# A change to a kernel

A Trainium2 kernel in raw Bass. Each change is traced through the code before it is run; then its result is given, and at the end why.

## The inputs

From the reference program:

~~~python
kernel_name = 'mk_prb_d2_jaxref_r8_f9c1cd'
~~~

The reference program's inputs, by name, type and shape:

~~~text
L0_attn_x: float32 [32, 256, 128]
L0_attn_Wq: float32 [128, 128]
L0_attn_bq: float32 [128]
L0_attn_Wdown: float32 [128, 32]
L0_attn_bdown: float32 [32]
L0_attn_Wup: float32 [32, 256]
L0_attn_bup: float32 [256]
L0_attn_Wout: float32 [128, 128]
L0_attn_bout: float32 [128]
L0_ffn_W_gate: float32 [128, 8]
L0_ffn_W_in: float32 [8, 128, 512]
L0_ffn_b_in: float32 [8, 512]
L0_ffn_W_out: float32 [8, 512, 128]
L0_ffn_b_out: float32 [8, 128]
L1_attn_W_in: float32 [128, 384]
L1_attn_b_in: float32 [384]
L1_attn_k0: float32 [1, 128, 128]
L1_attn_k1: float32 [1, 128, 128]
L1_attn_gamma: float32 [128]
L1_attn_beta: float32 [128]
L1_attn_W_out: float32 [128, 128]
L1_attn_b_out: float32 [128]
L1_ffn_gate_w: float32 [8, 128]
L1_ffn_w1: float32 [8, 128, 512]
L1_ffn_b1: float32 [8, 512]
L1_ffn_w2: float32 [8, 512, 128]
L1_ffn_b2: float32 [8, 128]
~~~

## The kernel

This version passes the check below. Parts that the changes do not touch are left out, as marked.

~~~python
import concourse.bass as bass
from concourse import mybir
from contextlib import ExitStack
P = 128
BATCH, TIME, D = 32, 256, 128
BLKS = TIME // P
NT = BATCH * BLKS
H, DH = 16, 8
LAT = 32
E, HID = 8, 512
MK = HID // P
FT = 256
# ... lines 13 to 15 left out
DR = D + 2
# ... lines 17 to 20 left out
SCALE = float(DH) ** -0.5
EPS = 1e-5
BIG = 3.0e38
C_ID, C_TRI, C_R8, C_THR, C_IOTA = 0, P, 2 * P, 2 * P + E, 2 * P + E + NT * P // FT
C_END = C_IOTA + NFL + 2
NTHR = NT * P // FT
W_Q, W_G0, W_O0, W_IN1, W_G1, W_O1, W_GAM, W_BET, W_END = 0, 128, 136, 264, 648, 656, 784, 785, 786
R_END = 1024
B_QKV, B_O0, B_IN1, B_O1, B_END = 0, 3 * D, 4 * D, 7 * D, 8 * D
WCAT = HID + MK * D + MK
NPAIR = NT // 2
NG = NT // 4
OWN = 11
T_FIRST = 10
QKV_APART = T_FIRST + 2
def tiles_of(b):
# ... lines 37 to 43 stand in the diff
    fp32, bf16, i32, u32 = mybir.dt.float32, mybir.dt.bfloat16, mybir.dt.int32, mybir.dt.uint32
    ALU, ACT, AX = mybir.AluOpType, mybir.ActivationFunctionType, mybir.AxisListType
    ds = bass.ds
    ctx = ExitStack()
    with ctx:
        def sb(name, shape, dt=fp32):
            return ctx.enter_context(nc.sbuf_tensor(name, shape, dt))
        def sem(name):
            return ctx.enter_context(nc.semaphore(name))
        def dram(name, shape, dt=fp32):
            return nc.dram_tensor(name, shape, dt, kind="Internal").ap()
        sorted_x = [dram(f"sorted_x{n}", (NFILL * FILL * P, DR)) for n in range(2)]
        y_d = [dram(f"y_tok{n}", (2 * TOKS + FILL * P, D)) for n in range(2)]
        xt_d = dram("xt_d", (NG, P, 4 * P))
        bo3_d = [dram(f"bo3_{n}", (3, E * D), bf16) for n in range(2)]
        b3_d = dram("b3_d", (3, B_END), bf16)
        res_d = dram("res_d", (P, NT * D))
        X = sb("X", [P, NT, D])
        XN = sb("XN", [P, NT, DR])
        BG = sb("BG", [P, 16384])
        FF = sb("FF", [P, 8736])
# ... lines 65 to 74 left out
        xg = sb("xg", [P, 2, 4 * P])
# ... lines 76 to 79 left out
        rstd = sb("rstd", [P, 2, NT])
        shift = sb("shift", [P, 2, NT])
# ... lines 82 to 105 left out
        OT = BG[:, 15456:15712]
        Y0 = BG[:, 0:8192].rearrange("p (s c n) -> p s c n", s=4, c=8)
        xT0 = BG[:, 0:4096].rearrange("p (s n) -> p s n", s=8)
        biasf = BG[0:E, 8192:8576]
        biasr = BG[0:E, 8576:8960]
        bias3 = BG[0:E, 8960:9536].bitcast(bf16).rearrange("p (i n) -> p i n", i=3)
        kvf = BG[0:1, 9536:9792]
        kvr = BG[0:1, 9792:10048]
        kv3 = BG[0:1, 10048:10432].bitcast(bf16).rearrange("p (i n) -> p i n", i=3)
        inf = BG[0:1, 10432:10816]
        inr = BG[0:1, 10816:11200]
        in3 = BG[0:1, 11200:11776].bitcast(bf16).rearrange("p (i n) -> p i n", i=3)
        V = BG[:, 0:8192]
        X1 = BG[:, 8192:16384]
        R = X1.rearrange("p (j d) -> p j d", d=D)
        X2 = X[:, :, :].rearrange("p j d -> p (j d)")
# ... lines 122 to 133 stand in the diff
        pat = TPB[:, 3072:3072 + FILL * DR]
        rts = [[a[:, i * 512:(i + 1) * 512].rearrange("p (j e) -> p j e", e=E) for i in range(7)] for a in (FF, TPB)]
        rcmps = [a[:, 3072:3072 + NFL * E] for a in (FF, TPB)]
        patr = pat.rearrange("p (r d) -> p r d", r=FILL)
        tp = [a.rearrange("p (c n) -> p c n", c=8) for a in (TPB[:, 0:2048], TPB[:, 2048:4096], FF[:, 5664:7712])]
        ps = [ctx.enter_context(nc.psum_tensor(f"ps{i}", [P, 512], fp32)) for i in range(8)]
        psH = ps[0:4]
        psT, psY, psQ, psA = ps[4:8]
        psC = [psQ, psA]
        psS = [psH[2], psH[3]]
        psO = [psH[2], psH[3], psQ, psA]
        psV = [psT, psY, psH[0], psH[1]]
        psP = psA
        s_x = [sem(f"x_loaded{i}") for i in range(4)]
        s_cst = sem("weights_loaded")
        s_w3 = sem("kv_weights_loaded")
# ... lines 150 to 170 left out
        s_shift = sem("shift_ready")
        s_tr = sem("xn_transposed")
        s_xt = sem("xT_ready")
        s_gate = sem("gate_logits")
        s_xtst = [sem(f"xT_stored{i}") for i in range(8)]
        s_ex = sem("gate_exp")
        s_rin = sem("route_exp_in")
        s_tot = sem("route_totals")
        s_rank = sem("route_counts_in")
        s_rows = sem("row_indices_ready")
        s_route = sem("routed")
        s_sc = sem("rows_scattered")
        s_w = [sem(f"expert_tile_loaded{i}") for i in range(4)]
        s_xs = [sem(f"rows_loaded{i}") for i in range(4)]
        s_XT = sem("rows_transposed")
        s_xsT = sem("xsT_ready")
        s_H = sem("hidden_psum")
        s_gelu = sem("hidden_ready")
# ... lines 189 to 195 stand in the diff
        s_pp = sem("pool_product_halves")
        s_own = sem("vector_products_ready")
        s_S = sem("scores_psum")
        s_sub = sem("scores_ready")
        s_exp = sem("probs_ready")
        s_pv = sem("values_weighted")
        s_on = sem("heads_ready")
        s_ot = sem("heads_transposed")
        s_otsb = sem("headsT_ready")
# ... lines 205 to 213 stand in the diff
        s_pev = sem("projection_ready")
        s_gps = sem("second_gate_psum")
        s_gev = sem("second_gate_ready")
        s_tp = [sem(f"toeplitz_loaded{i}") for i in range(3)]
        s_cmm = sem("conv_psum")
        s_cev = sem("conv_ready")
        s_cg = sem("conv_gathered")
        s_ctr = sem("conv_transposed")
        s_cT = sem("convT_ready")
        s_ops = sem("conv_out_psum")
        s_oev = sem("conv_out_added")
        s_out = sem("out_stored")
        block = ctx.enter_context(nc.Block())
        x_v = x.rearrange("b (k p) d -> p k b d", p=P)
        out_v = out.rearrange("b (k p) d -> p k b d", p=P)
        sx_v = [t[0:NF * FT, :].rearrange("(f p r) d -> f p (r d)", p=P, r=FR) for t in sorted_x]
        fill_v = [t.rearrange("(c p r) d -> c p (r d)", p=P, r=FILL) for t in sorted_x]
# ... lines 231 to 236 stand in the diff
            if n > 0:
                eng.wait_ge(s, n)
        def qk_product(eng, b, t, h0=0, n=H):
            q = qkv[:, b % 4, t, h0 * DH:(h0 + n) * DH].rearrange("p (h e) -> p h e", h=n)
            k = qkv[:, b % 4, t, D:2 * D].rearrange("p (g e) -> p g e", g=H)
            o = t * 2048 + h0 * D
            return eng.tensor_tensor(
                prod[:, b % 2, o:o + n * D].rearrange("p (h g e) -> p h g e", h=n, g=H),
                q[:, :, None, :].to_broadcast([P, n, H, DH]), k[:, None, :, :].to_broadcast([P, n, H, DH]), ALU.mult)
        @block.sync
        def _(sp):
            for c in range(4):
                k, b0 = c // 2, (c % 2) * 16
                sp.dma_start(X[:, c * 16:(c + 1) * 16, :], x_v[:, k, b0:b0 + 16, :]).then_inc(s_x[c], 16)
            xt_pairs = xt_d.rearrange("g p (h n) -> g h p n", h=2)
            def fill(layer, c):
                sp.dma_start(fill_v[layer][c, :, :], pat).then_inc(s_zf[layer], 16)
            def load_xp(m):
                wait(sp, s_qps, 2 * (m - 4) + 2)
                sp.dma_start(xp[:, m % 4, :], xt_pairs[m // 2, m % 2, :, :]).then_inc(s_xp[m % 4], 16)
            sp.wait_ge(s_pat, 1)
            for c in range(NFILL - NG):
                fill(0, c)
            for g in range(NG):
                sp.wait_ge(s_xt, g + 1)
                sp.dma_start(xt_d[g, :, :], xT0[:, g % 8, :]).then_inc(s_xtst[g % 8], 16)
                fill(0, NFILL - NG + g)
                if g == 1:
                    for s in range(2):
                        sp.wait_ge(s_xtst[s], 16)
                    for m in range(4):
                        load_xp(m)
            for s in range(8):
                sp.wait_ge(s_xtst[s], 16 * (NG // 8))
            def load_rows(layer, f):
                G = layer * NF + f
                sp.dma_start(xs[:, G % 4, :, :].rearrange("p r n -> p (r n)"), sx_v[layer][f, :, :])\
                    .then_inc(s_xs[G % 4], 16)
            def load_weights(layer, f):
                G = layer * NF + f
                e = sp.value_load(eid[0:1, f:f + 1], min_val=0, max_val=E - 1)
                sp.dma_start(wc[:, G % 4, :], moe[layer][ds(e, 1), :, :].rearrange("a p n -> p (a n)"))\
                    .then_inc(s_w[G % 4], 16)
                sp.dma_start(bo[0:3, G % 4, :], bo3_d[layer][:, ds(e * D, D)]).then_inc(s_w[G % 4], 16)
            def first_tiles(layer):
                sp.wait_ge(s_route, layer + 1)
                for f in range(4):
                    load_weights(layer, f)
                sp.wait_ge(s_sc, 16 * 2 * NT * (layer + 1))
                for f in range(4):
                    load_rows(layer, f)
            def tile_ahead(layer, f):
                sp.wait_ge(s_yev, layer * NF + f - 3)
                load_rows(layer, f)
                load_weights(layer, f)
            def store_out(i):
                sp.wait_ge(s_oev, 2 * i + 2)
                sp.wait_ge(s_comb, 8 + i + 1)
                k, b0 = i // 4, (i % 4) * 8
                sp.dma_start(out_v[:, k, b0:b0 + 8, :], R[:, 8 * i:8 * i + 8, :]).then_inc(s_out, 16)
            def load_outputs(layer):
                for s in range(4):
# ... lines 299 to 311 stand in the diff
            for m in range(4, T_FIRST + 4):
                load_xp(m)
                for c in range(2 * (m - 4), min(2 * (m - 4) + 2, NFILL)):
                    fill(1, c)
            first_tiles(0)
            for b in range(T_FIRST, LAST_STEP + 1):
                if b + 4 < NPAIR:
                    load_xp(b + 4)
                for f in tiles_of(b):
                    if f + 4 < NF:
                        tile_ahead(0, f + 4)
            load_outputs(0)
            for i in range(8):
                sp.wait_ge(s_comb, i + 1)
                sp.dma_start(res_d[:, i * 1024:(i + 1) * 1024], X2[:, i * 1024:(i + 1) * 1024]).then_inc(s_resst, 16)
            def conv_matrices(cv):
                for n in range(D // 8):
                    N = 16 * cv + n
                    wait(sp, s_cmm, N - 2)
                    if N == 2:
                        sp.wait_ge(s_gps, NG)
                    src = bass.AP(kpad[cv].tensor, n * (8 * 3 * TAPS) + cv, [[1, P], [3 * TAPS, 8], [1, 2 * P]])
                    sp.dma_start(tp[N % 3], src).then_inc(s_tp[N % 3], 16)
            sp.wait_ge(s_zf[1], 16 * NFILL)
            sp.wait_ge(s_route, 2)
            conv_matrices(0)
            conv_matrices(1)
            sp.wait_ge(s_cev, 16)
            first_tiles(1)
            for f in range(4, NF):
                if f == 8:
                    sp.wait_ge(s_resst, 16 * 8)
                if 8 <= f < 16:
                    i = f - 8
                    sp.dma_start(X1[:, i * 1024:(i + 1) * 1024], res_d[:, i * 1024:(i + 1) * 1024]).then_inc(s_resld, 16)
# ... lines 347 to 350 left out
            sp.wait_ge(s_out, 16 * 8)
            for n in range(2):
                sp.wait_ge(s_zf[n], 16 * NFILL)
        @block.gpsimd
        def _(pool):
            psteps = [0]
            def plink(ins):
                psteps[0] += 1
                ins.then_inc(s_pst, 1)
                pool.wait_ge(s_pst, psteps[0])
            plink(pool.memset(pat, 0.0))
# ... lines 362 to 364 left out
            def split(dst, src, left):
                plink(pool.tensor_copy(dst[:, 0, :], src))
                plink(pool.tensor_tensor(left, src, dst[:, 0, :], ALU.subtract))
                plink(pool.tensor_copy(dst[:, 1, :], left))
                plink(pool.tensor_tensor(left, left, dst[:, 1, :], ALU.subtract))
                plink(pool.tensor_copy(dst[:, 2, :], left))
# ... lines 371 to 388 left out
            pool.wait_ge(s_b3xst, 16)
            pool.dma_start(b3[0:3, B_IN1:B_O1], b3_d[:, B_IN1:B_O1]).then_inc(s_b3x, 16)
            def beside_tensor_engine(layer, n):
                if layer == 0:
                    if n >= 14 and n % 6 == 2:
                        b, half = divmod((n - 14) // 6, 2)
                        if half:
                            wait(pool, s_pv, b)
                        else:
                            pool.wait_ge(s_own, b + 2)
                elif n < 34:
                    if n >= 6 and n % 4 == 2:
                        pool.wait_ge(s_pps, min(14 + n // 2, NT // 2))
                elif n >= 40 and n % 6 == 4:
                    pool.wait_ge(s_cmm, min((n - 40) // 3 + 1, 2 * D // 8))
            def scatter(layer):
# ... lines 405 to 411 stand in the diff
                    plink(pool.tensor_copy(XN[:, :, D].bitcast(u32), tags[:, k, :]))
                    for j in range(NT):
                        beside_tensor_engine(layer, k * NT + j)
                        pool.indirect_dma_start(
                            sorted_x[layer], bass.IndirectOffsetOnAxis(ap=idx[:, k, j:j + 1], axis=0),
                            XN[:, j, :], None).then_inc(s_sc, 16)
            def scatter_outputs(layer, f):
                G = layer * NF + f
                pool.wait_ge(s_yev, G + 1)
                for r in range(FR):
                    pool.indirect_dma_start(
                        y_d[layer], bass.IndirectOffsetOnAxis(ap=yidx[:, G % 4, r:r + 1], axis=0),
                        ys[:, G % 4, r * D:(r + 1) * D], None).then_inc(s_ysc[G % 4], 16)
            scatter(0)
            for b in range(OWN - 1, LAST_STEP + 1):
                late = [f - 3 for f in tiles_of(b) if f >= 3]
                if b + 1 < NPAIR:
                    pool.wait_ge(s_qkv, 2 * (b + 1) + 2)
                    pool.wait_ge(s_sub, b + 1)
                    for t in range(2):
                        qk_product(pool, b + 1, t).then_inc(s_pp, 1)
                for f in late:
# ... lines 434 to 442 stand in the diff
            act.dma_start(rws, rows).then_inc(s_cst, 16)
            act.dma_start(biasf[:, 0:D], rows.rearrange("a (r d) -> (a r) d", d=D)).then_inc(s_bf, 16)
            act.dma_start(cst[:, :], consts).then_inc(s_cst, 16)
            act.dma_start(w1s[:, :], w128).then_inc(s_cst, 16)
            for layer in range(2):
                act.dma_start(biasf[:, (1 + layer) * D:(2 + layer) * D], bout_d[layer]).then_inc(s_bf, 16)
            def copy_xT(layer, g):
                G = layer * NG + g
                act.wait_ge(s_tr, G + 1)
                if layer == 0:
                    wait(act, s_gate, G - 7)
                    wait(act, s_xtst[g % 8], 16 * (g // 8))
                    act.copy(xT0[:, g % 8, :], psH[g % 2][:, :]).then_inc(s_xt, 1)
                else:
                    act.copy(HT[:, g, :], psH[g % 4][:, :]).then_inc(s_xt, 1)
            def std_dev(n, j0, j1, norms):
                act.wait_ge(s_var, n)
                act.activation(sdev[:, 0:norms, j0:j1], var[:, 0:norms, j0:j1], ACT.Sqrt).then_inc(s_rstd, 1)
            def rows_T(layer, f):
                G = layer * NF + f
                act.wait_ge(s_XT, G + 1)
                wait(act, s_H, 2 * (G - 2) + 2)
                act.copy(xsT[:, G % 2, :], psT[:, 0:FT]).then_inc(s_xsT, 1)
            def gelus(layer, f):
                G = layer * NF + f
                wait(act, s_Y, G - 1)
# ... lines 469 to 474 left out
            def expert_evac(layer, f):
                G = layer * NF + f
                act.wait_ge(s_Y, G + 1)
                wait(act, s_ysc[G % 4], 32 * (G // 4))
# ... lines 479 to 483 left out
            def evac_qkv(m, t):
                bank = qkv_bank(m, t)
                act.wait_ge(s_qps, 2 * m + t + 1)
                if t == 0:
                    wait(act, s_pv, m - 3)
                if m < OWN:
                    if t == 0:
                        wait(act, s_own, m - 1)
                    for dst, c in ((psH[m % 2][:, t * D:(t + 1) * D], 0), (qkv[:, m % 4, t, D:2 * D], D)):
                        act.copy(dst.rearrange("p (e h) -> p e h", e=DH),
# ... lines 494 to 497 left out
            def pair_heads(b):
                act.wait_ge(s_ot, b + 1)
                wait(act, s_ao, b)
                act.copy(OT, psQ[:, 0:256]).then_inc(s_otsb, 1)
            def pair_exp(b):
                act.wait_ge(s_sub, b + 1)
                wait(act, s_pv, b)
                act.activation(psP[:, :], S[:, b % 2, :], ACT.Exp, scale=SCALE).then_inc(s_exp, 1)
            std_dev(1, *FIRST[0], 1)
            std_dev(2, *FIRST[1], 1)
            for g in range(8):
                copy_xT(0, g)
            std_dev(3, *FIRST[2], 1)
            for g in range(8, 12):
                copy_xT(0, g)
            std_dev(4, *FIRST[3], 1)
            for g in range(12, NG):
                copy_xT(0, g)
# ... lines 516 to 523 left out
            for b in range(LAST_STEP + 1):
# ... lines 525 to 528 left out
                for c in range(max(len(tiles), 3)):
                    if c < len(tiles):
                        gelus(0, tiles[c])
                    if c == 0 and 3 <= b < NPAIR + 3:
                        pair_heads(b - 3)
                    if c == 2 and b + 2 < NPAIR:
                        evac_qkv(b + 2, 0)
                    if c == (1 if b < T_FIRST else 2) and b < NPAIR:
                        pair_exp(b)
                    if c < len(tiles) and tiles[c] > 0:
                        expert_evac(0, tiles[c] - 1)
                    if c < len(tiles) and tiles[c] + 2 < NF:
                        rows_T(0, tiles[c] + 2)
                    if c < len(tiles) and tiles[c] == NF - 1:
                        expert_evac(0, NF - 1)
                    if c == 2 and b + 2 < NPAIR:
# ... lines 545 to 567 stand in the diff
            act.wait_ge(s_xt, 2 * NG)
            reverse(0)
            reverse(1)
            act.wait_ge(s_rin, 2)
# ... lines 572 to 578 stand in the diff
            for u in range(NT // 2):
                act.wait_ge(s_pps, u + 1)
                act.copy(VX1j[:, 2 * u:2 * u + 2, :], psV[u % 4][:, :].rearrange("p (j n) -> p j n", j=2))\
                    .then_inc(s_pev, 1)
                if u % 2 == 1 and u // 2 + 2 < NG:
                    reverse(u // 2 + 2)
            rows_T(1, 0)
            rows_T(1, 1)
            for f in range(NF):
                gelus(1, f)
                if f > 0:
                    expert_evac(1, f - 1)
                if f + 2 < NF:
                    rows_T(1, f + 2)
            expert_evac(1, NF - 1)
            def out_T(g):
                act.wait_ge(s_ctr, g + 1)
                wait(act, s_ops, g - 1)
                act.copy(xT[:, g % 2, :], psH[g % 2][:, :]).then_inc(s_cT, 1)
            for g in range(NG):
                out_T(g)
        @block.tensor
        def _(pe):
# ... lines 602 to 618 left out
            def transposes_and_gates(layer, wg):
                if layer == 1:
                    pe.wait_ge(s_xup, NPAIR)
                    pe.wait_ge(s_qkv, 2 * NPAIR)
                    pe.wait_ge(s_gelu, NF)
                    pe.wait_ge(s_yev, NF)
                def gates(g):
                    pe.wait_ge(s_xt, NG * layer + g + 1)
                    if layer == 0 and g == 12:
                        pe.wait_ge(s_inf, 1)
                    for k in range(4):
                        j = 4 * g + k
                        bank, c0 = (psQ, j * E) if j < 48 else (psA, (j - 48) * E)
                        n = min(P, 512 - c0)
                        src = xT0[:, g % 8, :] if layer == 0 else HT[:, g, :]
                        t = pe.matmul(bank[:, c0:c0 + n], src[:, k * P:(k + 1) * P],
                                      w1s[:, wg:wg + n], start=True, stop=True)
                    t.then_inc(s_gate, 1)
                for g in range(NG):
                    if layer == 0:
                        bank = psH[g % 2]
                        pe.wait_ge(s_xn, g + 1)
# ... lines 641 to 647 stand in the diff
                        t = pe.transpose(bank[:, k * P:(k + 1) * P], src, ident)
                    t.then_inc(s_tr, 1)
                    if g > 0:
                        gates(g - 1)
                gates(NG - 1)
            def route_counts(layer):
                pe.wait_ge(s_rank, layer + 1)
                pe.matmul(psA[:, 0:E], tri, small[:, 0, :], start=True, stop=True)
                pe.matmul(psA[:, E:2 * E], ones[:, :], small[:, 0, :], start=True, stop=True).then_inc(s_tot, 1)
            def rows_X(layer, f):
                G = layer * NF + f
                pe.wait_ge(s_xs[G % 4], 16 * (G // 4 + 1))
                wait(pe, s_xsT, G)
                for r in range(FR):
                    t = pe.transpose(psT[:, r * P:(r + 1) * P], xs[:, G % 4, r, 0:D], ident)
                t.then_inc(s_XT, 1)
            def hidden(layer, f):
# ... lines 665 to 667 left out
                wait(pe, s_gelu, G - 1)
# ... lines 669 to 675 left out
            def expert_out(layer, f):
                G = layer * NF + f
                pe.wait_ge(s_gelu, G + 1)
                wait(pe, s_yev, G)
# ... lines 680 to 687 left out
            def heads_T(b):
                pe.wait_ge(s_on, b + 1)
                pe.wait_ge(s_qkv, 2 * min(b + 5, NPAIR))
                wait(pe, s_xup, b)
# ... lines 692 to 702 left out
            def sum_products(b):
                pe.wait_ge(s_own, b + 1)
                wait(pe, s_sub, b - 1)
# ... lines 706 to 710 left out
            def qkv_tile(m, t):
# ... lines 712 to 714 left out
                if m < QKV_APART:
                    wait(pe, s_qkv, 2 * m - 1 + t)
                else:
                    pe.wait_ge(s_qkv, 2 * m + t)
                    if t == 0:
                        wait(pe, s_xup, m - 4)
# ... lines 721 to 732 left out
            for b in range(LAST_STEP + 1):
# ... lines 734 to 737 left out
                for c in range(max(len(tiles), 3)):
                    if c == 1 and 3 <= b < NPAIR + 3:
# ... lines 740 to 746 left out
                    if c == 0 and 3 <= b < NPAIR + 3:
                        heads_T(b - 3)
                    if c == 2 and b + 2 < NPAIR:
# ... lines 750 to 754 left out
                    if c == 2 and b + 2 < NPAIR:
                        qkv_tile(b + 2, 1)
            transposes_and_gates(1, W_G1)
            def project(u):
                wait(pe, s_pev, u - 3)
# ... lines 760 to 770 left out
            def project_gate2(g):
                wait(pe, s_gev, g - 1)
# ... lines 773 to 781 left out
            for u in range(NT // 2):
# ... lines 783 to 785 left out
                if u >= NT // 2 - NG + 2:
                    project_gate2(u - (NT // 2 - NG + 2))
            for g in range(NG - 2, NG):
                project_gate2(g)
            pe.wait_ge(s_pev, NT // 2)
            def convolution(cv):
                diag = P if cv == 0 else 0
                for n in range(D // 8):
                    N = 16 * cv + n
                    pe.wait_ge(s_tp[N % 3], 16 * (N // 3 + 1))
                    wait(pe, s_cev, N - 1)
# ... lines 797 to 817 left out
            def out_tiles_T(g):
                pe.wait_ge(s_cg, g + 1)
                wait(pe, s_cT, g - 1)
                for k in range(4):
                    t = pe.transpose(psH[g % 2][:, k * P:(k + 1) * P], X[:, 4 * g + k, :], ident)
                t.then_inc(s_ctr, 1)
            def out_project(g):
                pe.wait_ge(s_cT, g + 1)
                wait(pe, s_oev, g - 3)
# ... lines 827 to 834 left out
            for g in range(NG):
                if g + 1 < NG:
# ... lines 837 to 839 left out
        def _(dve):
# ... lines 841 to 845 left out
            def link(ins):
                dve.wait_ge(s_v, mark(ins))
# ... lines 848 to 853 left out
            def variance(j0, j1, norms):
                me, qe, mo, qo = (stats[:, j0:j1, i] for i in (1, 2, 4, 5))
                mn, rv, tm = mean[:, j0:j1], rawv[:, j0:j1], tmp[:, 0, j0:j1]
                dve.tensor_tensor(mn, me, mo, ALU.add)
                dve.tensor_tensor(rv, qe, qo, ALU.add)
                link(dve.tensor_tensor(tm, me, mo, ALU.subtract))
                link(dve.scalar_tensor_tensor(out=tm, in0=tm, scalar=0.25, in1=tm, op0=ALU.mult, op1=ALU.mult))
                link(dve.scalar_tensor_tensor(out=rv, in0=rv, scalar=1.0 / D, in1=tm, op0=ALU.mult, op1=ALU.add))
                t = dve.tensor_scalar(var[:, 0, j0:j1], rv, 1.0, EPS, ALU.mult, ALU.add)
                if norms == 2:
                    t = dve.tensor_scalar(var[:, 1, j0:j1], rv, 1.0 + EPS, EPS * EPS, ALU.mult, ALU.add)
                t.then_inc(s_var, 1)
            def inverse_root(n, j0, j1, norms):
                r, v, t, sd = (a[:, 0:norms, j0:j1] for a in (rstd, var, tmp, sdev))
# ... lines 868 to 870 left out
                link(dve.tensor_tensor(t, r, r, ALU.mult))
                link(dve.scalar_tensor_tensor(out=t, in0=t, scalar=-0.5, in1=v, op0=ALU.mult, op1=ALU.mult))
                link(dve.scalar_tensor_tensor(out=r, in0=t, scalar=1.5, in1=r, op0=ALU.add, op1=ALU.mult))
                return dve.scalar_tensor_tensor(
                    out=shift[:, 0:norms, j0:j1], in0=mean[:, None, j0:j1].to_broadcast([P, norms, j1 - j0]), scalar=-0.5,
                    in1=r, op0=ALU.mult, op1=ALU.mult)
            def norm_rows(j):
                return dve.tensor_scalar(XN[:, j, 0:D], X[:, j, :], rstd[:, 0, j:j + 1], shift[:, 0, j:j + 1],
                                         ALU.mult, ALU.add)
            def normalise(j0, j1):
                for j in range(j0, j1):
                    t = norm_rows(j)
# ... lines 883 to 890 left out
            def route_scores(layer):
                dve.wait_ge(s_gate, NG * (layer + 1))
# ... lines 893 to 898 left out
                else:
                    rt_X, ratio = rts[1][6], best[:, 5, :]
                    dve.tensor_tensor(rt_X[:, 0:48, :], first, ratio[:, 0:48, None].to_broadcast([P, 48, E]), ALU.mult)
                    link(dve.tensor_tensor(rt_X[:, 48:NT, :], rest, ratio[:, 48:NT, None].to_broadcast([P, 16, E]),
                                           ALU.mult))
                    link(dve.tensor_reduce(m1, rt_X, AX.X, ALU.max))
                    link(dve.tensor_tensor(rt_X, rt_X, bt(m1, E), ALU.subtract))
                    dve.sem_inc(s_rin, 1)
            def route_softmax():
                rt_L, rt_X = rts[1][0], rts[1][6]
                dve.wait_ge(s_ex, 2)
                link(dve.tensor_reduce(m1, rt_X, AX.X, ALU.add))
                link(dve.reciprocal(m2, m1))
                link(dve.tensor_tensor(rt_L, rt_X, bt(m2, E), ALU.mult))
            def route_best(layer, n):
                rt_L, oh1, oh2, t0 = rts[layer][0:4]
                m, k, oh = ((m1, k1, oh1), (m2, k2, oh2))[n]
                link(dve.tensor_reduce(m, rt_L, AX.X, ALU.max))
                link(dve.tensor_tensor(t0, rt_L, bt(m, E), ALU.is_equal))
                link(dve.tensor_tensor(t0, t0, be(rank8), ALU.mult))
                link(dve.tensor_reduce(k, t0, AX.X, ALU.max))
                link(dve.tensor_tensor(oh, be(rank8), bt(k, E), ALU.is_equal))
                if n == 0:
                    link(dve.scalar_tensor_tensor(out=rt_L, in0=oh, scalar=-BIG, in1=rt_L, op0=ALU.mult, op1=ALU.add))
            def route_weights(layer):
                if layer == 0:
                    dve.wait_ge(s_ex, 1)
                    link(dve.tensor_scalar(tb, ta, 1.0, None, ALU.add))
                    link(dve.reciprocal(wt[:, 0, :], tb))
                    link(dve.tensor_tensor(wt[:, 1, :], ta, wt[:, 0, :], ALU.mult))
                else:
                    link(dve.tensor_tensor(ta, m1, m2, ALU.add))
                    link(dve.tensor_scalar(ta, ta, 1e-9, None, ALU.add))
                    link(dve.reciprocal(tb, ta))
                    dve.tensor_tensor(wt[:, 0, :], m1, tb, ALU.mult)
                    link(dve.tensor_tensor(wt[:, 1, :], m2, tb, ALU.mult))
            def route_ranks(layer):
# ... lines 936 to 939 left out
                link(dve.tensor_tensor(Mk, oh1, oh2, ALU.add))
                for e in range(E):
                    sc = dve.tensor_tensor_scan(C[:, :, e], ones[:, 0:NT], Mk[:, :, e], 0.0, ALU.mult, ALU.add)
                link(sc)
                dve.tensor_copy(small[:, 0, :], C[:, NT - 1, :]).then_inc(s_rank, 1)
            def route_offsets(layer):
# ... lines 946 to 951 left out
                link(dve.tensor_reduce(nt, cmp, AX.X, ALU.add))
                link(dve.tensor_tensor_scan(end, ones[:, 0:E], nt, 0.0, ALU.mult, ALU.add))
                link(dve.tensor_tensor(off, end, nt, ALU.subtract))
                link(dve.tensor_scalar(off, off, float(FT), -1.0, ALU.mult, ALU.add))
                link(dve.tensor_tensor(off, off, base, ALU.add))
                link(dve.tensor_tensor(C, C, be(off), ALU.add))
            def route_rows(layer):
                rt_L, oh1, oh2, t0, _, C, _ = rts[layer]
                rcmp = rcmps[layer]
                for k, oh in ((0, oh1), (1, oh2)):
                    link(dve.tensor_tensor(t0, C, oh, ALU.mult))
                    link(dve.tensor_reduce(ta, t0, AX.X, ALU.add))
# ... lines 964 to 969 left out
                link(dve.tensor_reduce(ef, ecmp, AX.X, ALU.add))
                dve.tensor_scalar(eid[:, :], ef, float(E - 1), None, ALU.min).then_inc(s_route, 1)
            def own_product(b):
                dve.wait_ge(s_qkv, 2 * b + 2)
                n = DH // 2
                for t in range(2):
                    for e0 in (0, n):
# ... lines 977 to 979 left out
                        i = dve.tensor_tensor(
                            prod[:, b % 2, o:o + n * H * H].rearrange("p (e h g) -> p e h g", e=n, h=H),
                            q[:, :, :, None].to_broadcast([P, n, H, H]), k[:, :, None, :].to_broadcast([P, n, H, H]),
                            ALU.mult)
                i.then_inc(s_own, 1)
            def scores(b):
# ... lines 986 to 989 left out
                else:
                    dve.wait_ge(s_pp, 2 * (b - OWN) + 2)
                    link(dve.tensor_reduce(S[:, b % 2, :], prod[:, b % 2, :].rearrange("p (n d) -> p n d", d=DH),
                                           AX.X, ALU.add))
                    raw = S3
                wait(dve, s_sub, b)
                link(dve.tensor_reduce(Mx, raw, AX.X, ALU.max))
                dve.tensor_tensor(S3, raw, Mx[:, :, None].to_broadcast([P, 2 * H, H]), ALU.subtract).then_inc(s_sub, 1)
            def add_heads(b):
                dve.wait_ge(s_ao, b + 1)
                xv = X[:, 2 * b:2 * b + 2, :].rearrange("p a d -> p (a d)")
                dve.tensor_tensor(xv, xv, psQ[:, 0:256], ALU.add).then_inc(s_xup, 1)
            def weighted(b):
                dve.wait_ge(s_exp, b + 1)
                summed = mark(dve.tensor_reduce(Sm, psP[:, :].rearrange("p (n g) -> p n g", g=H), AX.X, ALU.add))
                for t in range(2):
                    v = qkv[:, b % 4, t, 2 * D:3 * D].rearrange("p (e g) -> p e g", e=DH)
                    for h0 in (0, H // 2):
                        n, o, so = H // 2, t * 2048 + h0 * D, t * 256 + h0 * H
                        i = dve.tensor_tensor(
                            prodv[:, o:o + n * D].rearrange("p (h e g) -> p h e g", h=n, e=DH),
                            psP[:, so:so + n * H].rearrange("p (h g) -> p h g", h=n)[:, :, None, :]
                            .to_broadcast([P, n, DH, H]),
                            v[:, None, :, :].to_broadcast([P, n, DH, H]), ALU.mult)
                i.then_inc(s_pv, 1)
                dve.wait_ge(s_v, summed)
                inverted = mark(dve.reciprocal(Rc, Sm))
                if b >= 2:
                    add_heads(b - 2)
                dve.wait_ge(s_pv, b + 1)
                reduced = mark(dve.tensor_reduce(O, prodv.rearrange("p (n g) -> p n g", g=H), AX.X, ALU.add))
                dve.wait_ge(s_v, max(inverted, reduced))
# ... lines 1022 to 1034 stand in the diff
                i = dve.memset(a, 0.0)
            link(i)
            dve.memset(ones3[0:3, :], 1.0).then_inc(s_b3set, 1)
            dve.wait_ge(s_w3, 16)
            dve.tensor_copy(bdn[:, :], w3s[:, P + 2 * D:P + 2 * D + 1].to_broadcast([LAT, P])).then_inc(s_set, 1)
            def first_stats(n):
                stats_of(X, *FIRST[n], loads=True)
                variance(*FIRST[n], 1)
            def first_rows(n):
                link(inverse_root(n + 1, *FIRST[n], 1))
                normalise(*FIRST[n])
            first_stats(0)
            first_stats(1)
            first_rows(0)
            dve.wait_ge(s_bps, 1)
            dve.tensor_copy(kvf, psY[0:1, 0:2 * D]).then_inc(s_kv, 1)
# ... lines 1051 to 1059 left out
            route_scores(0)
            route_best(0, 0)
            route_best(0, 1)
            route_ranks(0)
            route_weights(0)
            route_offsets(0)
            route_rows(0)
            for s in range(8):
                dve.wait_ge(s_xtst[s], 16 * (NG // 8))
            own_product(0)
            dve.wait_ge(s_bo3st, 32)
            dve.wait_ge(s_b3xst, 16)
            for b in range(NPAIR + 1):
                if b + 1 < OWN:
                    own_product(b + 1)
                if b < NPAIR:
# ... lines 1076 to 1099 stand in the diff
            route_best(1, 1)
            route_ranks(1)
# ... lines 1102 to 1109 stand in the diff
                dve.tensor_copy(X2j[:, 4 * g:4 * g + 4, :], psH[2 + g % 2][:, :].rearrange("p (j n) -> p j n", j=4))\
                    .then_inc(s_gev, 1)
            def conv_gate(cv, n, gate):
                dve.wait_ge(s_cmm, 16 * cv + n + 1)
                sl = slice(512 * n, 512 * n + 512)
                dve.tensor_tensor(V[:, sl], psC[n % 2][:, :], gate[:, sl], ALU.mult).then_inc(s_cev, 1)
            dve.wait_ge(s_pev, NT // 2)
            dve.wait_ge(s_gev, NG)
            for n in range(D // 8):
                conv_gate(0, n, X1)
            for n in range(D // 8):
                conv_gate(1, n, X2)
            dve.wait_ge(s_cev, 32)
            for g in range(NG):
                dve.tensor_copy(X[:, 4 * g:4 * g + 4, :], Vj[:, 4 * g:4 * g + 4, :]).then_inc(s_cg, 1)
            dve.wait_ge(s_resld, 128)
            for i in range(8):
                rv = R[:, 8 * i:8 * i + 8, :]
                t = dve.tensor_tensor(rv, rv, XN[:, 8 * i:8 * i + 8, 0:D], ALU.add)
            link(t)
            def block_out(g):
                dve.wait_ge(s_ops, g + 1)
                rv = R[:, 4 * g:4 * g + 4, :].rearrange("p a d -> p (a d)")
                dve.tensor_tensor(rv, rv, psO[g % 4][:, :], ALU.add).then_inc(s_oev, 1)
            for g in range(4):
# ... lines 1135 to 1141 stand in the diff
def kernel(**inputs):
    import numpy as _np
    import concourse.bacc as _bacc
    from concourse import mybir as _mybir
    from concourse.bass_utils import run_bass_kernel_spmd as _run
    a = {k: _np.asarray(v) for k, v in inputs.items()}
    consts = _np.concatenate([
        _np.eye(P), _np.triu(_np.ones((P, P)), 1), _np.tile(_np.arange(E, 0, -1), (P, 1)),
        _np.tile(FT * _np.arange(NTHR), (P, 1)), _np.tile(_np.arange(NFL), (P, 1)),
        -1.0 * (_np.arange(P)[:, None] >= [[1, 2]])], 1).astype(_np.float32)
    def experts(w_in, b_in, w_out):
        return _np.concatenate([w_in, w_out.reshape(E, MK, P, D).transpose(0, 2, 1, 3).reshape(E, P, MK * D),
                                b_in.reshape(E, MK, P).transpose(0, 2, 1)], 2)
    def padded(k):
        return _np.pad(k, ((0, 0), (TAPS, TAPS)))
    arrays = {
# ... lines 1158 to 1179 left out
~~~

## The check

Each version is built for the chip and then run in the instruction-level simulator with its race detector on. The run must end, and the outputs must be finite and agree with the reference within bounds. A version can fail by a data race, a semaphore race, a deadlock, NaN or inf, wrong values, a read of memory that it has not written, or a refusal by the build. The simulator fills memory that was never written with NaN and refuses most reads of bytes that still belong to an earlier tile.

## Change 1, to the kernel above

~~~diff
--- before.py
+++ after.py
@@ -37,7 +37,8 @@
     f0, f1 = (7 * (b - T_FIRST + i) // 2 for i in range(2))
     return [f for f in range(max(f0, 0), min(f1, NF))]
 FIRST = tuple((j, j + 16) for j in range(0, NT, 16))
-ROWS_EARLY, ROWS_ACT = 3, 11
+ROWS_POOL = 8
+ROWS_PARTS = 7
 COUNTS_AT = 7
 LAST_STEP = max(NPAIR + 2, T_FIRST + 2 * NF // 7)
 def mixed_layers(nc, x, consts, w128, w32, rows, moe0, bout0, moe1, bout1, kpad0, kpad1, out):
@@ -122,12 +123,12 @@
         Vj = V.rearrange("p (d j) -> p j d", j=NT)
         VX1j = BG[:, :].rearrange("p (d j) -> p j d", j=NT)
         X2j = X2.rearrange("p (d j) -> p j d", j=NT)
-        Yr = [Y0, Y0]
         wc = FF[:, 0:4112].rearrange("p (s n) -> p s n", s=4)
         xs = FF[:, 4112:4112 + 4 * FR * DR].rearrange("p (s r n) -> p s r n", s=4, r=FR)
         xsT = FF[:, 5152:5664].rearrange("p (s n) -> p s n", s=2)
         hT = FF[:, 5664:7712].rearrange("p (s m n) -> p s m n", s=2, m=MK)
         ys = FF[:, 7712:8736].rearrange("p (s n) -> p s n", s=4)
+        Y0f = FF[:, 0:8192].rearrange("p (s c n) -> p s c n", s=4, c=8)
         HT = FF[:, 0:8192].rearrange("p (g n) -> p g n", g=NG)
         rws = TPB[0:1, 0:R_END]
         qkv = TPB[:, 0:3072].rearrange("p (s t n) -> p s t n", s=4, t=2)
@@ -189,7 +190,7 @@
         s_Y = sem("expert_out_psum")
         s_yev = sem("expert_out_ready")
         s_ysc = [sem(f"expert_out_scattered{i}") for i in range(4)]
-        s_yl = [sem(f"token_outputs_loaded{i}") for i in range(4)]
+        s_yl = [sem(f"token_outputs_loaded{i}") for i in range(8)]
         s_xp = [sem(f"xp_loaded{i}") for i in range(4)]
         s_qps = sem("qkv_psum")
         s_qkv = sem("qkv_ready")
@@ -205,9 +206,10 @@
         s_ao = sem("attention_out_psum")
         s_xup = sem("attention_added")
         s_comb = sem("combined")
+        s_ysum = sem("expert_outputs_summed")
         s_resst = sem("x1_stored")
         s_resld = sem("x1_loaded")
-        s_hg = sem("hn_ready")
+        s_hg = [sem(f"gate_rows{n}") for n in range(2)]
         s_xnr = sem("layer1_rows_ready")
         s_rev = sem("reversed_times_ready")
         s_pps = sem("projection_psum")
@@ -231,6 +233,8 @@
         y_v = [t[0:2 * TOKS, :].rearrange("(p n) d -> p (n d)", p=P) for t in y_d]
         moe, bout_d, kpad = [moe0, moe1], [bout0, bout1], [kpad0, kpad1]
         YW = 8 * 2 * D
+        def outputs(layer, i):
+            return Y0f[:, i, :, :] if layer == 0 and i < 4 else Y0[:, i % 4, :, :]
         def qkv_bank(m, t):
             return (psT, psY)[t] if m < QKV_APART else psQ
         def wait(eng, s, n):
@@ -299,13 +303,13 @@
                     last = max(G for G in range((layer + 1) * NF) if G % 4 == s)
                     sp.wait_ge(s_ysc[s], 32 * (last // 4 + 1))
                 for i in range(8):
-                    if layer == 0 and i == 0:
+                    if layer == 0 and i == 4:
                         sp.wait_ge(s_sub, NPAIR)
                     if layer == 1 and i == 0:
                         sp.wait_ge(s_cg, NG)
-                    wait(sp, s_comb, 8 * layer + i - 3 if i >= 4 else 0)
-                    sp.dma_start(Yr[layer][:, i % 4, :, :].rearrange("p c n -> p (c n)"),
-                                 y_v[layer][:, i * YW:(i + 1) * YW]).then_inc(s_yl[i % 4], 16)
+                    wait(sp, s_comb, 8 + i - 3 if layer == 1 and i >= 4 else 0)
+                    sp.dma_start(outputs(layer, i).rearrange("p c n -> p (c n)"),
+                                 y_v[layer][:, i * YW:(i + 1) * YW]).then_inc(s_yl[i], 16)
                     if layer == 1 and i >= 4:
                         store_out(i - 4)
             sp.wait_ge(s_bo3st, 32)
@@ -405,7 +409,7 @@
                 pool.wait_ge(s_rows, layer + 1)
                 pool.wait_ge(s_zf[layer], 16 * NFILL)
                 if layer == 1:
-                    pool.wait_ge(s_xnr, 8)
+                    pool.wait_ge(s_xnr, ROWS_PARTS)
                 for k in range(2):
                     wait(pool, s_sc, 16 * NT * (2 * layer + k))
                     pool.tensor_copy(XN[:, :, D + 1], wt[:, k, :])
@@ -434,9 +438,27 @@
                     scatter_outputs(0, f)
             for f in range(NF - 3, NF):
                 scatter_outputs(0, f)
+            def add_outputs(layer, i):
+                pool.wait_ge(s_yl[i], 16 * (layer + 1))
+                y = outputs(layer, i)
+                return pool.tensor_tensor(y[:, :, 0:D], y[:, :, 0:D], y[:, :, D:2 * D], ALU.add)
+            for i in range(8):
+                plink(add_outputs(0, i))
+                pool.wait_ge(s_xup, 4 * i + 4)
+                xv = X[:, 8 * i:8 * i + 8, :]
+                pool.tensor_tensor(xv, xv, outputs(0, i)[:, :, 0:D], ALU.add).then_inc(s_comb, 1)
+            pool.wait_ge(s_comb, 8)
+            for q in range(3):
+                pool.wait_ge(s_shift, q + 1)
+                for j in range(16 * q, 16 * q + ROWS_POOL):
+                    t = pool.tensor_scalar(XN[:, j, 0:D], X[:, j, :], rstd[:, 0, j:j + 1], shift[:, 0, j:j + 1],
+                                           ALU.mult, ALU.add)
+                t.then_inc(s_xnr, 1)
             scatter(1)
             for f in range(NF):
                 scatter_outputs(1, f)
+            for i in range(1, 7):
+                add_outputs(1, i).then_inc(s_ysum, 1)
         @block.scalar
         def _(act):
             act.dma_start(w3s[:, :], w32).then_inc(s_w3, 16)
@@ -545,23 +567,19 @@
                         evac_qkv(b + 2, 1)
             def norm_rows(dst, j, n):
                 return act.activation(dst, X[:, j, :], ACT.Identity, scale=rstd[:, n, j:j + 1], bias=shift[:, n, j:j + 1])
+            std_dev(5, 0, 16, 2)
             for q in range(4):
-                std_dev(5 + q, 16 * q, 16 * q + 16, 2)
-                if q > 0:
-                    for g in range(4 * q - 4, 4 * q):
-                        copy_xT(1, g)
                 act.wait_ge(s_shift, q + 1)
-                for g in range(4 * q, 4 * q + 4):
+                for g in (4 * q, 4 * q + 2):
                     wait(act, s_tr, NG + g - 1 if g >= 2 else 0)
                     for k in range(4):
-                        t = norm_rows(xg[:, g % 2, k * D:(k + 1) * D], 4 * g + k, 1)
-                    t.then_inc(s_hg, 1)
+                        t = norm_rows(xg[:, 0, k * D:(k + 1) * D], 4 * g + k, 1)
+                    t.then_inc(s_hg[0], 1)
+                for g in range(4 * q, 4 * q + 3):
+                    copy_xT(1, g)
                 if q < 3:
-                    for j in range(16 * q, 16 * q + ROWS_EARLY):
-                        t = norm_rows(XN[:, j, 0:D], j, 0)
-                    t.then_inc(s_xnr, 1)
-            for g in range(12, 16):
-                copy_xT(1, g)
+                    std_dev(6 + q, 16 * q + 16, 16 * q + 32, 2)
+                copy_xT(1, 4 * q + 3)
             def reverse(g):
                 act.copy(xT[:, g % 2, :].rearrange("p (k n) -> p k n", k=4),
                          HT[:, g, :].rearrange("p (k n) -> p k n", k=4)[:, :, ::-1]).then_inc(s_rev, 1)
@@ -572,7 +590,7 @@
             lg = rts[1][6].rearrange("p j e -> p (j e)")
             act.activation(lg, lg, ACT.Exp).then_inc(s_ex, 1)
             for q in range(3):
-                for j in range(16 * q + ROWS_EARLY, 16 * q + ROWS_ACT):
+                for j in range(16 * q + ROWS_POOL, 16 * q + 16):
                     t = norm_rows(XN[:, j, 0:D], j, 0)
                 t.then_inc(s_xnr, 1)
             act.wait_ge(s_comb, 8)
@@ -641,7 +659,7 @@
                         wait(pe, s_xt, g - 1)
                     else:
                         bank = psH[g % 4]
-                        pe.wait_ge(s_hg, g + 1)
+                        pe.wait_ge(s_hg[g % 2], g // 2 + 1)
                         wait(pe, s_xt, NG + g - 3 if g >= 4 else 0)
                     for k in range(4):
                         src = XN[:, 4 * g + k, 0:D] if layer == 0 else xg[:, g % 2, k * D:(k + 1) * D]
@@ -1022,13 +1040,16 @@
                 wait(dve, s_ot, b - 2)
                 dve.tensor_tensor(On[:, b % 3, :].rearrange("p (n e) -> p n e", e=DH), O.rearrange("p (n e) -> p n e", e=DH),
                                   Rc[:, :, None].to_broadcast([P, 2 * H, DH]), ALU.mult).then_inc(s_on, 1)
-            def combine(layer, dst, i):
-                dve.wait_ge(s_yl[i % 4], 16 * (2 * layer + i // 4 + 1))
-                y = Yr[layer][:, i % 4, :, :]
-                dv = dst[:, 8 * i:8 * i + 8, :]
-                link(dve.tensor_tensor(dv, dv, y[:, :, D:2 * D], ALU.add))
-                dve.tensor_tensor(dv, dv, y[:, :, 0:D], ALU.add).then_inc(s_comb, 1)
-                dve.wait_ge(s_comb, 8 * layer + i + 1)
+            def combine(i):
+                y = outputs(1, i)
+                rv = R[:, 8 * i:8 * i + 8, :]
+                if 1 <= i < 7:
+                    dve.wait_ge(s_ysum, i)
+                else:
+                    dve.wait_ge(s_yl[i], 32)
+                    link(dve.tensor_tensor(rv, rv, y[:, :, D:2 * D], ALU.add))
+                dve.tensor_tensor(rv, rv, y[:, :, 0:D], ALU.add).then_inc(s_comb, 1)
+                dve.wait_ge(s_comb, 8 + i + 1)
             dve.memset(ones[:, :], 1.0)
             dve.memset(b3[:, :], 0.0)
             for a in (bo[:, :, :], ones3[:, :]):
@@ -1076,24 +1097,27 @@
                     scores(b)
                 if b >= 1:
                     weighted(b - 1)
-            for b in range(NPAIR - 2, NPAIR):
-                add_heads(b)
-            dve.wait_ge(s_xup, NPAIR)
+            add_heads(NPAIR - 2)
             for q in range(4):
-                for i in (2 * q, 2 * q + 1):
-                    combine(0, X, i)
+                dve.wait_ge(s_comb, 2 * q + 2)
                 stats_of(X, 16 * q, 16 * q + 16)
+                if q == 0:
+                    add_heads(NPAIR - 1)
                 variance(16 * q, 16 * q + 16, 2)
                 inverse_root(5 + q, 16 * q, 16 * q + 16, 2).then_inc(s_shift, 1)
+                dve.wait_ge(s_shift, q + 1)
+                for g in (4 * q + 1, 4 * q + 3):
+                    wait(dve, s_tr, NG + g - 1 if g >= 2 else 0)
+                    for j in range(4 * g, 4 * g + 4):
+                        t = dve.tensor_scalar(xg[:, 1, (j - 4 * g) * D:(j - 4 * g + 1) * D], X[:, j, :], rstd[:, 1, j:j + 1],
+                                              shift[:, 1, j:j + 1], ALU.mult, ALU.add)
+                    t.then_inc(s_hg[1], 1)
             ratio = best[:, 5, :]
             link(dve.tensor_tensor(ratio, rstd[:, 0, :], rstd[:, 1, :], ALU.mult))
             link(dve.tensor_tensor(ratio, ratio, var[:, 1, :], ALU.mult))
-            dve.wait_ge(s_shift, 4)
-            for q in range(4):
-                for j in range(16 * q + (ROWS_ACT if q < 3 else 0), 16 * q + 16):
-                    t = norm_rows(j)
-                if q % 2 == 1:
-                    t.then_inc(s_xnr, 1)
+            for j in range(48, NT):
+                t = norm_rows(j)
+            t.then_inc(s_xnr, 1)
             route_scores(1)
             route_softmax()
             route_best(1, 0)
@@ -1102,8 +1126,9 @@
             route_weights(1)
             route_offsets(1)
             route_rows(1)
-            dve.wait_ge(s_xnr, 8)
-            dve.wait_ge(s_hg, NG)
+            dve.wait_ge(s_xnr, ROWS_PARTS)
+            for n in range(2):
+                dve.wait_ge(s_hg[n], NG // 2)
             dve.wait_ge(s_resst, 16 * 8)
             for g in range(NG):
                 dve.wait_ge(s_gps, g + 1)
@@ -1135,7 +1160,7 @@
                 block_out(g)
             for i in range(8):
                 dve.wait_ge(s_oev, 2 * i + 2)
-                combine(1, R, i)
+                combine(i)
                 for g in (2 * i + 4, 2 * i + 5):
                     if g < NG:
                         block_out(g)
~~~

### Trace

1. Hunks in order.
- Constants: `ROWS_EARLY`/`ROWS_ACT` become `ROWS_POOL = 8`, `ROWS_PARTS = 7`.
- `Yr` goes; `Y0f` is a view of FF 0:8192.
- `s_yl` grows from 4 to 8; `s_ysum` is new; `s_hg` becomes two.
- `outputs` picks `Y0f` or `Y0`; `load_outputs` changes its waits.
- The gpsimd queue gains the layer 0 combine, 24 rows of XN, and six layer 1 sums. `scatter(1)` waits for 7.
- Scalar queue: even `xg` groups, all `copy_xT(1, g)`, rows 8..15 of three quarters.
- Tensor queue waits on `s_hg[g % 2]`.
- Vector queue: shorter `combine`, late `add_heads(31)`, odd `xg` groups, rows 48..63.

2. `Y0f` covers `wc`, `xs`, `xsT`, `hT` and ys columns 7712:8192. Can the loads i = 0..3 overwrite live expert data, since they no longer wait for `s_sub`? Before them, SP runs `sp.wait_ge(s_ysc[s], 32 * (last // 4 + 1))` for all four slots. Each scatter followed `pool.wait_ge(s_yev, G + 1)`, each evacuation followed `s_Y`, and those products followed `s_gelu`. The last tile's completion therefore covers weights, rows, hidden values and `ys`. The FF side is free.

3. Loads i = 4..7 go to `Y0[:, 0..3]`, BG 0:8192, used by earlier attention products. `if layer == 0 and i == 4: sp.wait_ge(s_sub, NPAIR)` precedes them, the same guard as the old i = 0 load. Eight loads now have eight slots: FF 0, 2048, 4096, 6144 and the same offsets in BG. No layer 0 reuse needs `s_comb`.

4. Shapes: 4 * 8 * 256 = 8192 columns, and each slot flattens to YW = 2048. Pool adds [P, 8, 128] SBUF fp32 operands, without PSUM. Its `tensor_scalar` takes [P, 1] SBUF scalars. These operands use memories the engine reaches.

5. Same-engine hazards on Pool: the Trainium skill's GPSIMD page warns that consecutive Pool instructions are not a barrier between cores. `plink(add_outputs(0, i))` waits on `s_pst` before the X add reads y. `pool.wait_ge(s_comb, 8)` covers X before the row norms. XN writes are followed by the wait on all `s_xnr` in `scatter(1)`. All three dependencies have waits.

6. Do the X adds meet the attention adds? Pool i = 0 wants `s_xup` 4, i = 1 wants 8, i = 7 wants 32. Tiles 8i..8i+7 are pairs 4i..4i+3, so each threshold matches. In the loop `weighted(31)` calls `add_heads(29)`; then 30 follows, and 31 follows `s_comb` 2 and the first `stats_of`. Could that cycle? `s_comb` 2 wants `s_xup` 8 and loads 0 and 1, which want the expert outputs. The tiles run out before step 34: with 7 tiles per two steps from step 10, about 72 tiles end near step 30. `heads_T(31)` waits only for `s_xup` 31, given by `add_heads(30)`. No cycle appears; i = 7 then gets its 32.

7. Sqrt chain: the act queue runs `std_dev(5)` first, then 6, 7, 8 at the ends of q = 0, 1, 2. Does it cycle with the odd rows? For q = 0, act writes group 0, then group 2 after `s_tr` 17. DVE writes group 1 with no transpose wait, and group 3 after `s_tr` 18. PE does T0 on `s_hg[0]` 1, T1 on `s_hg[1]` 1, gates 0 on `s_xt` 17, T2 on `s_hg[0]` 2. Act copies 0, 1, 2, then `std_dev(6)` waits for `s_var` 6. DVE reaches that after group 3, which needed only T1. Act then copies 3, which needs T3: `s_hg[1]` 2 and gates 1. Everything progresses.

8. Middle, q = 1: act group 4 waits `s_tr` 19, the read of group 2 from `xg[:, 0]`. DVE group 5 waits 20, the read of group 3. Act group 6 waits 21, meaning T4, which needs `s_hg[0]` 3, `s_xt` 17 and gates 2, all available. Last, q = 3: group 14 waits `s_tr` 29; T12 is issued after gates 10, whose copy is earlier in act's queue. Group 15 waits 30. T15 needs `s_hg[1]` 8 and `s_xt` 28. Both semaphores end at 8, as the later waits `NG // 2` want.

9. HT shares FF with `Y0f`. Copies 4q..4q+3 write exactly slot q. `s_shift` q+1 follows `s_comb` 2q+2, which is at least q+1, so Pool finished reading that slot. Each psH bank is reused only after `s_xt` NG+g-3, the copy of g-4.

10. DVE scalars: `dve.wait_ge(s_shift, q + 1)` precedes its use of `rstd` and `shift`. The `rstd` writes are linked. PE starts layer 1 transposes after `s_xup` 32, so psQ has been read.

11. XN rows: Pool takes 0..7, 16..23, 32..39; act takes 8..15, 24..31, 40..47; DVE takes 48..63. Increments are 3 + 3 + 1 = 7, equal to `ROWS_PARTS`. Waiting for the full total cannot pass with one missing. Overwriting X by X2j waits for `s_xnr` 7, both `s_hg` and `s_resst`. Layer 0 scatter reads of XN ended before the row loads of `first_tiles(0)`, hence before the combine.

12. `s_comb` is now raised by Pool to 8 and by DVE to 16. Can values mix? DVE waits for 8 at q = 3 before any layer 1 increment. SP's store waits i+1 up to 8 therefore count Pool only; act's wait for 8 before VX1j also covers all reads of Y0.

13. Layer 1: each `s_yl[i]` reaches 32. Load i ≥ 4 waits `s_comb` 8 + i - 3, the combine of i-4 in the same slot. Pool sums i = 1..6, raising `s_ysum` to i; DVE waits for that value. For i = 0 and 7, DVE waits 32 and adds both halves with a link. Pool i = 5 waits for load 5, after `s_comb` 10, after combine 1 consumed sum 1. Order closes. `dve.wait_ge(s_oev, 2 * i + 2)` still precedes the R add.

14. Values: x + (y0 + y1) replaces (x + y1) + y0, a rounding change. The norm formula is the same on all three engines. The body of `stats_of` is left out; the interposed `add_heads(31)` touches X tiles 62, 63 and psQ only.

15. The riskiest new access is the `Y0f` load over live expert buffers; the four `s_ysc` waits close it, and `s_shift` after `s_comb` closes the HT reuse. No fault was followed to a failure, so a pass is expected.

Verdict before the run: it passes the check (chance of passing: 87 in 100).

### Result

The version passed the check. It also gave the right result on a Trainium2 chip.

## Why change 1 passed

A near version failed with a semaphore race:

~~~text
SemaphoreRace: Pool (I-4367) waits for semaphore $165 token_outputs_loaded0 >= 16, which can be met by SP (I-1689) (incremented it to 16) and also by SP (I-1694) (incremented it to 32): on hardware the wait may pass after either.
~~~

From that version to this one:

~~~diff
--- before.py
+++ after.py
@@ -191,5 +191,5 @@
         s_yev = sem("expert_out_ready")
         s_ysc = [sem(f"expert_out_scattered{i}") for i in range(4)]
-        s_yl = [sem(f"token_outputs_loaded{i}") for i in range(4)]
+        s_yl = [sem(f"token_outputs_loaded{i}") for i in range(8)]
         s_xp = [sem(f"xp_loaded{i}") for i in range(4)]
         s_qps = sem("qkv_psum")
@@ -310,5 +310,5 @@
                     wait(sp, s_comb, 8 + i - 3 if layer == 1 and i >= 4 else 0)
                     sp.dma_start(outputs(layer, i).rearrange("p c n -> p (c n)"),
-                                 y_v[layer][:, i * YW:(i + 1) * YW]).then_inc(s_yl[i % 4], 16)
+                                 y_v[layer][:, i * YW:(i + 1) * YW]).then_inc(s_yl[i], 16)
                     if layer == 1 and i >= 4:
                         store_out(i - 4)
@@ -440,5 +440,5 @@
                 scatter_outputs(0, f)
             def add_outputs(layer, i):
-                pool.wait_ge(s_yl[i % 4], 16 * (2 * layer + i // 4 + 1))
+                pool.wait_ge(s_yl[i], 16 * (layer + 1))
                 y = outputs(layer, i)
                 return pool.tensor_tensor(y[:, :, 0:D], y[:, :, 0:D], y[:, :, D:2 * D], ALU.add)
@@ -1047,5 +1047,5 @@
                     dve.wait_ge(s_ysum, i)
                 else:
-                    dve.wait_ge(s_yl[i % 4], 16 * (2 + i // 4 + 1))
+                    dve.wait_ge(s_yl[i], 32)
                     link(dve.tensor_tensor(rv, rv, y[:, :, D:2 * D], ALU.add))
                 dve.tensor_tensor(rv, rv, y[:, :, 0:D], ALU.add).then_inc(s_comb, 1)
~~~

The easiest break was the completion count of the layer 0 output loads. Before the change, `s_yl[i % 4]` served loads i and i + 4, and `wait(sp, s_comb, 8 * layer + i - 3 if i >= 4 else 0)` held load 4 until `combine(0, X, 0)` had passed its wait for 16. The change drops that hold for layer 0, since loads 0 to 3 go to `Y0f` and 4 to 7 to `Y0`. The memory is disjoint, but a shared semaphore would not be. `sp.wait_ge(s_sub, NPAIR)` says nothing about Pool having passed its wait, or about load 0 having completed.

The near version kept four semaphores. Its message names Pool I-4367 waiting for 16, met by SP I-1689 (to 16) or I-1694 (to 32), likely loads 0 and 4.

Here `.then_inc(s_yl[i], 16)` and `pool.wait_ge(s_yl[i], 16 * (layer + 1))` leave one layer 0 increment per semaphore. The layer 1 increment to 32 comes after `sp.wait_ge(s_cg, NG)`, which DVE reaches only after `s_comb` 8, so after all eight Pool waits.

The message states the deciding rule. The Trainium skill's DMA page agrees: two DMAs in flight on one semaphore can fill a count before the first has landed. The near version on a chip: not run.

The trace in hindsight. The forecast was right. Steps 3 and 13 came nearest: eight slots without layer 0 reuse, and each `s_yl[i]` reaching 32. Neither asked whether loads i and i + 4 could meet one wait, and step 15 ranked `Y0f` over the expert buffers as riskiest instead.
Step 6, "waits only for `s_xup` 31", is false: `heads_T(31)` also waits for `s_on` 32 and `s_qkv` 64.
Step 7, "which needed only T1", is false: group 3 also stands behind `s_shift` 1.
Neither changes the finding.
Step 3's "used by earlier attention products", step 6's "about 72 tiles" and step 14's `stats_of` rest on left-out lines. The pass settles, for the simulator, the doubt over a cycle; the chip run gave the right result.

To carry over. When a change gives DMA loads separate buffers and drops the wait that ordered them, check whether two such loads still increment one semaphore, and whether the second's increment is ordered after the consumer's wait for the first, or after the first's own increment.
